# Split-precision convolution passes with the leftover low weights padded to 128 rows, and the vector engine's backward loop of the right/left sweep written out in full

A Trainium2 kernel in raw Bass, reviewed for correctness before it was run.

## The reference

~~~python
import numpy as np
import jax
import jax.numpy as jnp
def _softmax(x, axis=-1):
    return jax.nn.softmax(x, axis=axis)
def _gelu(x):
    return jax.nn.gelu(x, approximate=True)
def _silu(x):
    return jax.nn.silu(x)
def _sigmoid(x):
    return jax.nn.sigmoid(x)
def _layernorm(x, axis=-1, eps=1e-5):
    m = jnp.mean(x, axis=axis, keepdims=True)
    v = jnp.var(x, axis=axis, keepdims=True)
    return (x - m) / jnp.sqrt(v + eps)
def _scatter_add(tgt, idx, src, axis=0):
    return tgt.at[idx].add(src)
def _segment_sum(src, seg, n):
    return jax.ops.segment_sum(src, seg, n)
kernel_name = 'mk_conv_preact_d4_conv_nchw48_1a3fe1'
def setup_inputs(seed: int = 0):
    np.random.seed(seed)
    _w = jnp.asarray
    def _rec_inputs():
        import jax
        import jax.numpy as jnp
        _gk = jax.random.key(seed)
        x = -0.0004039 + 1 * jax.random.normal(jax.random.fold_in(_gk, 1), (4, 48, 256, 256), jnp.float32)
        return x
    x = _rec_inputs()
    def _L0_conv_setup():
        import jax, jax.numpy as jnp
        import numpy as np
        from jax import lax
        NUM_HEADS = 1
        DN = ('NCHW', 'OIHW', 'NCHW')
        EPS = 1e-12
        def _l2_normalize(t):
            n = jnp.sqrt(jnp.sum(t * t, axis=-1, keepdims=True))
            return t / jnp.maximum(n, EPS)
        key = jax.random.key(seed)
        k0, k1, k2, k3 = jax.random.split(key, 4)
        b, c, h, w = (4, 48, 256, 256)
        x = jax.random.normal(k0, (b, c, h, w), dtype=jnp.float32)
        qkv_w = jax.random.normal(k1, (3 * c, c, 1, 1), dtype=jnp.float32) * 0.05
        dw_w = jax.random.normal(k2, (3 * c, 1, 3, 3), dtype=jnp.float32) * 0.05
        proj_w = jax.random.normal(k3, (c, c, 1, 1), dtype=jnp.float32) * 0.05
        temperature = jnp.ones((NUM_HEADS, 1, 1), dtype=jnp.float32)
        return {'x': x, 'qkv_w': qkv_w, 'dw_w': dw_w, 'proj_w': proj_w, 'temperature': temperature}
    _L0_conv_all = _L0_conv_setup()
    _L0_conv_in = {k: v for k, v in _L0_conv_all.items() if k in ('qkv_w', 'dw_w', 'proj_w', 'temperature', )}
    del _L0_conv_all
    def _L1_conv_setup():
        import jax, jax.numpy as jnp
        import numpy as np
        B, C, H, W = (32, 48, 64, 128)
        K = 5
        def _conv1d(x, w, b):
            y = jax.lax.conv_general_dilated(x, w, window_strides=(1,), padding=[(2, 2)], dimension_numbers=('NCH', 'OIH', 'NCH'))
            return y + b[None, :, None]
        key = jax.random.key(seed)
        ks = jax.random.split(key, 7)
        s = 0.02
        return {'x': jax.random.normal(ks[0], (B, C, H, W), dtype=jnp.float32), 'down_w': jax.random.normal(ks[1], (C, C, K), dtype=jnp.float32) * s, 'down_b': jax.random.normal(ks[2], (C,), dtype=jnp.float32) * s, 'right_w': jax.random.normal(ks[3], (C, C, K), dtype=jnp.float32) * s, 'right_b': jax.random.normal(ks[4], (C,), dtype=jnp.float32) * s, 'left_w': jax.random.normal(ks[5], (C, C, K), dtype=jnp.float32) * s, 'left_b': jax.random.normal(ks[6], (C,), dtype=jnp.float32) * s}
    _L1_conv_all = _L1_conv_setup()
    _L1_conv_in = {k: v for k, v in _L1_conv_all.items() if k in ('down_w', 'down_b', 'right_w', 'right_b', 'left_w', 'left_b', )}
    del _L1_conv_all
    def _L2_conv_setup():
        import jax, jax.numpy as jnp
        import numpy as np
        B, C, H, W = (32, 48, 64, 128)
        K = 5
        def _conv1d(x, w, b):
            y = jax.lax.conv_general_dilated(x, w, window_strides=(1,), padding=[(2, 2)], dimension_numbers=('NCH', 'OIH', 'NCH'))
            return y + b[None, :, None]
        key = jax.random.key(seed)
        ks = jax.random.split(key, 7)
        s = 0.02
        return {'x': jax.random.normal(ks[0], (B, C, H, W), dtype=jnp.float32), 'down_w': jax.random.normal(ks[1], (C, C, K), dtype=jnp.float32) * s, 'down_b': jax.random.normal(ks[2], (C,), dtype=jnp.float32) * s, 'right_w': jax.random.normal(ks[3], (C, C, K), dtype=jnp.float32) * s, 'right_b': jax.random.normal(ks[4], (C,), dtype=jnp.float32) * s, 'left_w': jax.random.normal(ks[5], (C, C, K), dtype=jnp.float32) * s, 'left_b': jax.random.normal(ks[6], (C,), dtype=jnp.float32) * s}
    _L2_conv_all = _L2_conv_setup()
    _L2_conv_in = {k: v for k, v in _L2_conv_all.items() if k in ('down_w', 'down_b', 'right_w', 'right_b', 'left_w', 'left_b', )}
    del _L2_conv_all
    def _L3_conv_setup():
        import jax, jax.numpy as jnp
        import numpy as np
        B, C, H, W = (4, 48, 256, 256)
        HID = 96
        P = 8
        def _edffn(x, w_in, w_dw, fft_w, w_out):
            h = jnp.einsum('bchw,oc->bohw', x, w_in)
            h = jax.lax.conv_general_dilated(h, w_dw, window_strides=(1, 1), padding='SAME', feature_group_count=2 * HID, dimension_numbers=('NCHW', 'OIHW', 'NCHW'))
            x1, x2 = jnp.split(h, 2, axis=1)
            h = jax.nn.gelu(x1, approximate=False) * x2
            y = jnp.einsum('bchw,oc->bohw', h, w_out)
            b, c, hh, ww = y.shape
            hn, wn = (-hh % P, -ww % P)
            if hn or wn:
                y = jnp.pad(y, ((0, 0), (0, 0), (0, hn), (0, wn)), mode='reflect')
            Hp, Wp = (hh + hn, ww + wn)
            yp = y.reshape(b, c, Hp // P, P, Wp // P, P).transpose(0, 1, 2, 4, 3, 5)
            f = jnp.fft.rfft2(yp.astype(jnp.float32)) * fft_w
            yp = jnp.fft.irfft2(f, s=(P, P))
            y = yp.transpose(0, 1, 2, 4, 3, 5).reshape(b, c, Hp, Wp)
            return y[:, :, :hh, :ww]
        key = jax.random.key(seed)
        k0, k1, k2, k3, k4 = jax.random.split(key, 5)
        x = jax.random.normal(k0, (B, C, H, W), jnp.float32)
        w_in = jax.random.normal(k1, (2 * HID, C), jnp.float32) * 0.05
        w_dw = jax.random.normal(k2, (2 * HID, 1, 3, 3), jnp.float32) * 0.1
        fft_w = 1.0 + 0.1 * jax.random.normal(k3, (C, 1, 1, P, P // 2 + 1), jnp.float32)
        w_out = jax.random.normal(k4, (C, HID), jnp.float32) * 0.05
        return {'x': x, 'w_in': w_in, 'w_dw': w_dw, 'fft_w': fft_w, 'w_out': w_out}
    _L3_conv_all = _L3_conv_setup()
    _L3_conv_in = {k: v for k, v in _L3_conv_all.items() if k in ('w_in', 'w_dw', 'fft_w', 'w_out', )}
    del _L3_conv_all
    return {
        "x": x,
        "L0_conv_qkv_w": _L0_conv_in["qkv_w"],
        "L0_conv_dw_w": _L0_conv_in["dw_w"],
        "L0_conv_proj_w": _L0_conv_in["proj_w"],
        "L0_conv_temperature": _L0_conv_in["temperature"],
        "L1_conv_down_w": _L1_conv_in["down_w"],
        "L1_conv_down_b": _L1_conv_in["down_b"],
        "L1_conv_right_w": _L1_conv_in["right_w"],
        "L1_conv_right_b": _L1_conv_in["right_b"],
        "L1_conv_left_w": _L1_conv_in["left_w"],
        "L1_conv_left_b": _L1_conv_in["left_b"],
        "L2_conv_down_w": _L2_conv_in["down_w"],
        "L2_conv_down_b": _L2_conv_in["down_b"],
        "L2_conv_right_w": _L2_conv_in["right_w"],
        "L2_conv_right_b": _L2_conv_in["right_b"],
        "L2_conv_left_w": _L2_conv_in["left_w"],
        "L2_conv_left_b": _L2_conv_in["left_b"],
        "L3_conv_w_in": _L3_conv_in["w_in"],
        "L3_conv_w_dw": _L3_conv_in["w_dw"],
        "L3_conv_fft_w": _L3_conv_in["fft_w"],
        "L3_conv_w_out": _L3_conv_in["w_out"],
    }
def reference(x, L0_conv_qkv_w, L0_conv_dw_w, L0_conv_proj_w, L0_conv_temperature, L1_conv_down_w, L1_conv_down_b, L1_conv_right_w, L1_conv_right_b, L1_conv_left_w, L1_conv_left_b, L2_conv_down_w, L2_conv_down_b, L2_conv_right_w, L2_conv_right_b, L2_conv_left_w, L2_conv_left_b, L3_conv_w_in, L3_conv_w_dw, L3_conv_fft_w, L3_conv_w_out):
    import jax
    import jax.numpy as jnp
    def _L0_conv_ref(x, qkv_w, dw_w, proj_w, temperature):
        import jax, jax.numpy as jnp
        import numpy as np
        from jax import lax
        NUM_HEADS = 1
        DN = ('NCHW', 'OIHW', 'NCHW')
        EPS = 1e-12
        def _l2_normalize(t):
            n = jnp.sqrt(jnp.sum(t * t, axis=-1, keepdims=True))
            return t / jnp.maximum(n, EPS)
        b, c, h, w = x.shape
        heads = NUM_HEADS
        qkv = lax.conv_general_dilated(x, qkv_w, (1, 1), 'VALID', dimension_numbers=DN)
        qkv = lax.conv_general_dilated(qkv, dw_w, (1, 1), ((1, 1), (1, 1)), feature_group_count=3 * c, dimension_numbers=DN)
        q, k, v = jnp.split(qkv, 3, axis=1)
        q = q.reshape(b, heads, c // heads, h * w)
        k = k.reshape(b, heads, c // heads, h * w)
        v = v.reshape(b, heads, c // heads, h * w)
        q = _l2_normalize(q)
        k = _l2_normalize(k)
        attn = jax.nn.softmax(jnp.einsum('bhcn,bhdn->bhcd', q, k) * temperature, axis=-1)
        out = jnp.einsum('bhcd,bhdn->bhcn', attn, v).reshape(b, c, h, w)
        return lax.conv_general_dilated(out, proj_w, (1, 1), 'VALID', dimension_numbers=DN)
    def _L1_conv_ref(x, down_w, down_b, right_w, right_b, left_w, left_b):
        import jax, jax.numpy as jnp
        import numpy as np
        B, C, H, W = (32, 48, 64, 128)
        K = 5
        def _conv1d(x, w, b):
            y = jax.lax.conv_general_dilated(x, w, window_strides=(1,), padding=[(2, 2)], dimension_numbers=('NCH', 'OIH', 'NCH'))
            return y + b[None, :, None]
        Bb, Cc, Hh, Ww = x.shape
        def step(w, b):
            def f(carry, inp):
                nxt = inp + _conv1d(carry, w, b)
                return (nxt, nxt)
            return f
        xs = jnp.moveaxis(x, 2, 0)
        d0 = xs[0]
        _, d_rest = jax.lax.scan(step(down_w, down_b), d0, xs[1:])
        D = jnp.concatenate([d0[None], d_rest], 0)
        seq = jnp.concatenate([D[Hh - 3::-1], D[Hh - 1:Hh]], 0)
        u0 = D[Hh - 1]
        _, u_rest = jax.lax.scan(step(down_w, down_b), u0, seq)
        U = jnp.concatenate([u0[None], u_rest], 0)[::-1]
        ws = jnp.moveaxis(jnp.moveaxis(U, 0, 2), 3, 0)
        r0 = ws[0]
        _, r_rest = jax.lax.scan(step(right_w, right_b), r0, ws[1:])
        R = jnp.concatenate([r0[None], r_rest], 0)
        l0 = R[Ww - 1]
        _, l_rest = jax.lax.scan(step(left_w, left_b), l0, R[Ww - 2::-1])
        L = jnp.concatenate([l0[None], l_rest], 0)[::-1]
        return jnp.moveaxis(L, 0, 3)
    def _L2_conv_ref(x, down_w, down_b, right_w, right_b, left_w, left_b):
        import jax, jax.numpy as jnp
        import numpy as np
        B, C, H, W = (32, 48, 64, 128)
        K = 5
        def _conv1d(x, w, b):
            y = jax.lax.conv_general_dilated(x, w, window_strides=(1,), padding=[(2, 2)], dimension_numbers=('NCH', 'OIH', 'NCH'))
            return y + b[None, :, None]
        Bb, Cc, Hh, Ww = x.shape
        def step(w, b):
            def f(carry, inp):
                nxt = inp + _conv1d(carry, w, b)
                return (nxt, nxt)
            return f
        xs = jnp.moveaxis(x, 2, 0)
        d0 = xs[0]
        _, d_rest = jax.lax.scan(step(down_w, down_b), d0, xs[1:])
        D = jnp.concatenate([d0[None], d_rest], 0)
        seq = jnp.concatenate([D[Hh - 3::-1], D[Hh - 1:Hh]], 0)
        u0 = D[Hh - 1]
        _, u_rest = jax.lax.scan(step(down_w, down_b), u0, seq)
        U = jnp.concatenate([u0[None], u_rest], 0)[::-1]
        ws = jnp.moveaxis(jnp.moveaxis(U, 0, 2), 3, 0)
        r0 = ws[0]
        _, r_rest = jax.lax.scan(step(right_w, right_b), r0, ws[1:])
        R = jnp.concatenate([r0[None], r_rest], 0)
        l0 = R[Ww - 1]
        _, l_rest = jax.lax.scan(step(left_w, left_b), l0, R[Ww - 2::-1])
        L = jnp.concatenate([l0[None], l_rest], 0)[::-1]
        return jnp.moveaxis(L, 0, 3)
    def _L3_conv_ref(x, w_in, w_dw, fft_w, w_out):
        import jax, jax.numpy as jnp
        import numpy as np
        B, C, H, W = (4, 48, 256, 256)
        HID = 96
        P = 8
        def _edffn(x, w_in, w_dw, fft_w, w_out):
            h = jnp.einsum('bchw,oc->bohw', x, w_in)
            h = jax.lax.conv_general_dilated(h, w_dw, window_strides=(1, 1), padding='SAME', feature_group_count=2 * HID, dimension_numbers=('NCHW', 'OIHW', 'NCHW'))
            x1, x2 = jnp.split(h, 2, axis=1)
            h = jax.nn.gelu(x1, approximate=False) * x2
            y = jnp.einsum('bchw,oc->bohw', h, w_out)
            b, c, hh, ww = y.shape
            hn, wn = (-hh % P, -ww % P)
            if hn or wn:
                y = jnp.pad(y, ((0, 0), (0, 0), (0, hn), (0, wn)), mode='reflect')
            Hp, Wp = (hh + hn, ww + wn)
            yp = y.reshape(b, c, Hp // P, P, Wp // P, P).transpose(0, 1, 2, 4, 3, 5)
            f = jnp.fft.rfft2(yp.astype(jnp.float32)) * fft_w
            yp = jnp.fft.irfft2(f, s=(P, P))
            y = yp.transpose(0, 1, 2, 4, 3, 5).reshape(b, c, Hp, Wp)
            return y[:, :, :hh, :ww]
        return _edffn(x, w_in, w_dw, fft_w, w_out)
    def _gn(v, G=16, eps=1e-5):
        B_, C_, H_, W_ = v.shape
        g = v.reshape(B_, G, C_ // G, H_, W_)
        m = jnp.mean(g, axis=(2, 3, 4), keepdims=True)
        s = jnp.var(g, axis=(2, 3, 4), keepdims=True)
        return ((g - m) / jnp.sqrt(s + eps)).reshape(v.shape)
    def _ln_c(v, eps=1e-6):
        m = jnp.mean(v, axis=1, keepdims=True)
        s = jnp.var(v, axis=1, keepdims=True)
        return (v - m) / jnp.sqrt(s + eps)
    def _ln_t(v, eps=1e-5):
        m = jnp.mean(v, axis=-1, keepdims=True)
        s = jnp.var(v, axis=-1, keepdims=True)
        return (v - m) / jnp.sqrt(s + eps)
    def _to_tokens(v):
        B_, C_, H_, W_ = v.shape
        return v.reshape(B_, C_, H_ * W_).transpose(0, 2, 1)
    def _from_tokens(t, like):
        B_, C_, H_, W_ = like.shape
        return t.transpose(0, 2, 1).reshape(B_, C_, H_, W_)
    x = x + _L0_conv_ref(_gn(x), L0_conv_qkv_w, L0_conv_dw_w, L0_conv_proj_w, L0_conv_temperature)
    x = x + _L1_conv_ref(_gn(x), L1_conv_down_w, L1_conv_down_b, L1_conv_right_w, L1_conv_right_b, L1_conv_left_w, L1_conv_left_b)
    x = x + _L2_conv_ref(_gn(x), L2_conv_down_w, L2_conv_down_b, L2_conv_right_w, L2_conv_right_b, L2_conv_left_w, L2_conv_left_b)
    x = x + _L3_conv_ref(_gn(x), L3_conv_w_in, L3_conv_w_dw, L3_conv_fft_w, L3_conv_w_out)
    return x
_drawn_inputs = setup_inputs
def setup_inputs(seed=0):
    import zlib
    import numpy as np
    out = dict(_drawn_inputs(seed))
    spreads = {}
    factors = {'L0_conv_qkv_w': 8.0,
     'L0_conv_dw_w': 8.0,
     'L0_conv_proj_w': 8.0,
     'L1_conv_right_b': 4.586,
     'L1_conv_left_b': 4.056,
     'L2_conv_down_b': 3.943,
     'L2_conv_right_b': 7.209,
     'L2_conv_left_b': 5.983,
     'L3_conv_w_in': 8.0,
     'L3_conv_w_dw': 8.0,
     'L3_conv_fft_w': 8.0,
     'L3_conv_w_out': 8.0}
    for name, (base, spread) in spreads.items():
        noise = np.random.default_rng([zlib.crc32(name.encode()), seed]).standard_normal(out[name].shape)
        drawn = base * np.exp(spread * noise) if base else spread * noise
        out[name] = jnp.asarray(drawn.astype(out[name].dtype))
    for name, factor in factors.items():
        out[name] = (out[name] * factor).astype(out[name].dtype)
    return out
~~~

## The kernel before

This version passed the check below.

Parts that the change does not touch are left out, as marked.

~~~python
from contextlib import ExitStack
import numpy as np
import concourse.bass as bass
from concourse import mybir
F32 = mybir.dt.float32
F32R = mybir.dt.float32r
ACT = mybir.ActivationFunctionType
ALU = mybir.AluOpType
AX_X = mybir.AxisListType.X
B, C, H, W = 4, 48, 256, 256
C2 = 2 * C
BLK = 16
NB = H // BLK
HALF = BLK // 2
SUB = HALF * HALF
TILE = NB * 4 * B * SUB // 2
PAIRS = W // 2
PITCH = PAIRS + 2
GROUPS = 16
GN_EPS = 1e-5
L2_EPS = 1e-12
HID = 96
NSTAT = 4 * NB
class Phase:
# ... lines 25 to 27 left out
    def __enter__(self):
        self.ctx.__enter__()
        return self
    def __exit__(self, *a):
        self.ctx.__exit__(*a)
# ... lines 33 to 35 left out
    def sb(self, name, shape, dt=F32):
        return self.ctx.enter_context(self.nc.sbuf_tensor(f"{self.name}_{name}", shape, dt))
    def ps(self, name, shape=(128, 512)):
        return self.ctx.enter_context(self.nc.psum_tensor(f"{self.name}_{name}", list(shape), F32))
    def sem(self, name):
        self.sems.append(self.nc.alloc_semaphore(f"{self.name}_{name}"))
        return self.sems[-1]
    def block(self):
        self.passed = self.sem("passed")
        return self.ctx.enter_context(self.nc.Block())
    def hold(self, eng, sem, value):
        eng.wait_ge(sem, value)
        eng.sem_inc(self.passed, 1)
def row_block(t, hb):
    return t[hb].rearrange("wb hp wp c b s -> (wp c) (wb hp) (b s)")
def col_block(t, wb, hp, wp):
    return t[:, wb, hp, wp].rearrange("hb c b s -> c hb (b s)")
def step_view(tile, slow, r, b0, nb):
    v = tile.rearrange("p (k q b i j) -> p k q b i j", k=NB, q=2, b=B, i=HALF)
    v = v[:, :, r % 2, b0:b0 + nb]
    v = v[:, :, :, r // 2, :] if slow else v[:, :, :, :, r // 2]
    return v.rearrange("p k b j -> p b k j")
def stats_phase(nc, src, stats):
    with Phase(nc, "st") as ph:
# ... lines 60 to 82 left out
def stats_of(nc, tile, stats, b, part, n):
    v = tile[:, :].rearrange("p (k b s) -> p k b s", b=B, s=SUB)
    per = 2 * NB // 4
    return nc.vector.bn_stats(stats[:, b, bass.ds(n * 4 + part, 1), :].rearrange("p a s -> p (a s)"),
                              v[:, part * per:(part + 1) * per, b, :])
def norm_phase(nc, stats, group_avg, scale, shift, taps=()):
# ... lines 89 to 141 left out
RING = 2
DEPTH = 4
CHAINS = 2
ROW = B * PAIRS
TURN = H - 1
LAST = NB - 2
STEPS = 2 * H - 1
class Chain:
# ... lines 150 to 162 left out
    def line(self, t):
        return self.sums[t % DEPTH][0:C2, ROW // 2:ROW // 2 + ROW]
    def half_line(self, t, c):
        return self.sums[t % DEPTH][0:C2, ROW // 2 * (1 + c):ROW // 2 * (2 + c)]
    def high_of(self, t, b0, nb):
        return self.high[0:C2, t % RING, b0:b0 + nb, 1:1 + PAIRS]
    def low_of(self, t, b0, nb):
        return self.low[0:C2, t % RING, b0:b0 + nb, 1:1 + PAIRS]
    def clear(self, pool):
        g = self.nc.gpsimd
# ... lines 173 to 269 left out
def by_column(v):
    return v
def by_sub_block(v):
    return v.rearrange("p b (k j) -> p b k j", j=HALF)
def down_up_phase(nc, src, taps, scale, shift, down, dst):
    with Phase(nc, "du") as ph:
# ... lines 276 to 322 left out
        def _(act):
            def result(k, r):
                return step_view(wide[k][:, :], False, BLK - 1 - r, 0, B)
            def back(i, first=False):
                for k in range(2):
                    m = 2 * i + k
# ... lines 329 to 340 left out
            with act.Fori(0, NB // 2) as i:
                for k in range(2):
                    act.wait_ge(loaded[k], 16 * i + 16)
                    v = wide[k][:, :].rearrange("p (k b s) -> p k b s", b=B, s=SUB)
                    for b in range(B):
                        nc.scalar.activation(v[:, :, b], v[:, :, b], ACT.Identity, bias=shift[:, b:b + 1],
                                             scale=scale[:, b:b + 1]).then_inc(normed, 1)
            back(0, first=True)
            with act.Fori(1, NB // 2) as i:
                back(i)
        @block.tensor
        def _(pe):
# ... lines 353 to 355 left out
        def _(dve):
            def there(i, first=False):
                for k in range(2):
# ... lines 359 to 361 left out
                    for r in range(BLK):
                        for c in range(CHAINS):
                            if r == 0:
                                dve.wait_ge(normed, B * n + 2 * c + 2)
                            ch.add(dve, BLK * n + r, r, c, step_view(wide[k][:, :], True, r, 2 * c, 2),
                                   lines[k][:, r, 2 * c:2 * c + 2, :], by_sub_block)
            def back(i, first=False, last=False):
                for k in range(2):
                    m = 2 * i + k
# ... lines 371 to 390 left out
            dve.wait_ge(kept, 1)
            back(0, first=True)
            with dve.Fori(1, NB // 2 - 1) as i:
                back(i)
            back(NB // 2 - 1, last=True)
        @block.gpsimd
        def _(pool):
            ch.clear(pool)
            with pool.Fori(0, NB // 2) as i:
                for k in range(2):
                    for r in range(BLK):
                        for c in range(CHAINS):
                            ch.take_rest(pool, BLK * (2 * i + k) + r, r, c, lines[k][:, r, 2 * c:2 * c + 2, :])
            def back(i, lines_of):
                for r in range(lines_of):
                    for c in range(CHAINS):
                        ch.take_rest(pool, H + BLK * i + r, r, c, state[:, r % DEPTH, 2 * c:2 * c + 2, :])
            with pool.Fori(0, NB - 1) as i:
                back(i, BLK)
            back(NB - 1, BLK - 1)
PX_PARTS = 4
MEASURE_FROM = 3
REPACK_FROM = 4
def right_left_phase(nc, src, taps_right, taps_left, right, dst, residual, stats, patches=None):
    with Phase(nc, "rl") as ph:
        wide = [ph.sb(f"wide{k}", [C2, TILE]) for k in range(2)]
        lines = [ph.sb(f"lines{k}", [C2, BLK, B, PAIRS]) for k in range(2)]
        results = [ph.sb("wide2", [C2, TILE])] + wide
        state = ph.sb("state", [C2, DEPTH, B, PAIRS])
        px = [ph.sb(f"px{k}", [C2, 64 // PX_PARTS, 128]) for k in range(2)] if patches is not None else None
# ... lines 421 to 430 left out
        def pieces(t, n, tile):
            v4 = tile[:, :].rearrange("p (k q s) -> p k q s", q=2, s=B * SUB)
            return [(col_block(t, n, hp, wp), v4[hp * C:(hp + 1) * C, :, wp]) for hp in range(2) for wp in range(2)]
        @block.sync
        def _(sp):
# ... lines 436 to 440 left out
            def load_residual(m):
                for d, s in pieces(residual, NB - 1 - m, results[m % 3]):
                    sp.dma_start(s, d).then_inc(whole[m % 3], 16)
            def load_back(m):
# ... lines 445 to 449 left out
            def store_back(m):
                sp.wait_ge(placed, BLK * m + BLK)
                for d, s in pieces(dst, NB - 1 - m, results[m % 3]):
                    sp.dma_start(d, s).then_inc(back_out[m % 3], 16)
            def store_patches(m, q):
                if patches is None:
                    return
                sp.wait_ge(px_made, PX_PARTS * m + q + 1)
                n = NB - 1 - m
# ... lines 459 to 503 left out
        def _(act):
# ... lines 505 to 519 left out
            def repack(m, n):
# ... lines 521 to 523 left out
                if n % 4 == 0 and PX_PARTS * m + q >= 2:
                    act.wait_ge(px_stored[q % 2], 32 * ((PX_PARTS * m + q) // 2))
                v = results[m % 3][:, :].rearrange("p (k q b e i j) -> p k q b e i j", k=NB, q=2, b=B, e=2, i=HALF // 2)
                o = px[q % 2][:, :, :].rearrange("p (j q) (b k e) -> p q b e k j", q=2, b=B, e=2)
                ins_ = nc.scalar.copy(o[:, w, :, e], v[:, :, w, :, e, q].rearrange("p k b j -> p b k j"))
# ... lines 529 to 543 left out
        def _(pe):
            ch.plain_there(pe, taps_right)
            ch.filled_back(pe, taps_left)
        @block.vector
        def _(dve):
            def there(i, first=False):
                for k in range(2):
                    n = 2 * i + k
                    dve.wait_ge(loaded[k], 64 * i + 64)
                    if not first:
                        dve.wait_ge(stored[k], 16 * i)
                    for r in range(BLK):
                        for c in range(CHAINS):
                            ch.add(dve, BLK * n + r, r, c, step_view(wide[k][:, :], True, r, 2 * c, 2),
                                   lines[k][:, r, 2 * c:2 * c + 2, :], by_sub_block)
            def measure(m, n, tile):
                if n == 0:
                    dve.wait_ge(placed, BLK * m + BLK)
                last = stats_of(nc, tile, stats, n // 4, n % 4, m)
                if n == BLK - 1:
                    last.then_inc(measured, 1)
            def back(m, tile_of, start=0):
                for r in range(BLK):
                    if r >= start:
                        for c in range(CHAINS):
                            ch.split(dve, TURN + BLK * m + r, TURN + r, c)
                    if tile_of and (r >= MEASURE_FROM or tile_of(2) is not None):
                        d, n = (1, r - MEASURE_FROM) if r >= MEASURE_FROM else (2, BLK + r - MEASURE_FROM)
                        measure(m - d, n, tile_of(d))
            there(0, first=True)
            with dve.Fori(1, NB // 2) as i:
                there(i)
            back(0, None, start=1)
            back(1, lambda d: results[0] if d == 1 else None)
            for m in (2, 3):
                back(m, lambda d: results[(m - d) % 3])
            with dve.Fori(0, 4) as i:
                for j in range(3):
                    back(3 * i + 4 + j, lambda d: results[(4 + j - d) % 3])
            for n in range(BLK * NB - BLK - MEASURE_FROM, BLK * NB):
                measure(n // BLK, n % BLK, results[n // BLK % 3])
        @block.gpsimd
        def _(pool):
            def place(m, tile, count, first=False):
                pool.wait_ge(whole[tile], 64 * count + 64)
                for r in range(BLK):
                    if first and r == 0:
                        for c in range(CHAINS):
                            pool.wait_ge(ch.stepped[c], H)
                        row = lines[1][:, BLK - 1]
                    else:
                        pool.wait_ge(ch.copied, BLK * m + r)
                        row = state[:, (TURN + r) % DEPTH]
                    at = step_view(results[tile][:, :], False, BLK - 1 - r, 0, B)
                    nc.gpsimd.tensor_tensor(at, at, by_sub_block(row), ALU.add).then_inc(placed, 1)
            ch.clear(pool)
            with pool.Fori(0, NB // 2) as i:
                for k in range(2):
                    for r in range(BLK):
                        for c in range(CHAINS):
                            ch.take_rest(pool, BLK * (2 * i + k) + r, r, c, lines[k][:, r, 2 * c:2 * c + 2, :])
            place(0, 0, 0, first=True)
            with pool.Fori(0, 5) as i:
                for j in range(3):
                    place(3 * i + 1 + j, (1 + j) % 3, i + (1 + j) // 3)
STRIP = 8
NSTRIP = H // STRIP
SLOTS = 2
QK_COLS = 256
LEFT = 2 * C2 - 128
LEAD = 2
class RowStream:
    def __init__(self, nc, ph, src, scale, shift, per, plain=False, raws=2):
# ... lines 617 to 622 left out
        self.full = {q: [ph.sb(f"full_{q}{k}", [128, self.rows, PITCH], F32R) for k in range(SLOTS)]
                     for q in ("high", "low")}
        self.left = [ph.sb(f"left{k}", [128, self.rows, PITCH], F32R) for k in range(SLOTS)]
        self.zero = ph.sb("zero", [C2, PITCH])
        self.raw_in = [ph.sem(f"raw_in{k}") for k in range(raws)]
# ... lines 628 to 635 left out
    def loads_of(self, k):
        return len(range(k, NB, self.raws))
    def load(self, sp, b, hb):
        k = hb % self.raws
# ... lines 640 to 652 left out
    def sync_batch(self, sp, b, before_load, between, last):
        n = self.rows * PITCH - 1
        for u in range(NSTRIP):
            for q, made, done in (("high", self.rounded, self.next_high), ("low", self.rest, self.next_low)):
                self.ph.hold(sp, made, AHEAD + NSTRIP * b + u + 1)
                full = self.full[q][u % SLOTS][:, :, :].rearrange("p r j -> p (r j)").bitcast(F32)
                left = self.left[u % SLOTS][:, :, :].rearrange("p r j -> p (r j)").bitcast(F32)
                at = 0 if q == "high" else LEFT
                sp.dma_start(full[C2:128, 0:n], full[0:128 - C2, 1:n + 1]).then_inc(done[u % SLOTS], 16)
                sp.dma_start(left[at + C - (128 - C2):at + LEFT, 1:n + 1], full[C:C2, 0:n]).then_inc(done[u % SLOTS], 16)
                sp.dma_start(left[at:at + C - (128 - C2), 0:n], full[128 - C2:C, 1:n + 1]).then_inc(done[u % SLOTS], 16)
            if u % 2 == 0:
                before_load(b, u // 2)
# ... lines 666 to 673 left out
    def norm(self, act, b, hb):
        nc, k = self.nc, hb % 2
        scale, shift = self.scale[:, bass.ds(b, 1)], self.shift[:, bass.ds(b, 1)]
        if hb == NB:
            nc.scalar.copy(self.block[1 - k][:, BLK + 1, :], self.zero[:, :]).then_inc(self.whole, 1)
            return
        kr = hb % self.raws
        raw = self.raw[kr][:, :].rearrange("p (k q i j) -> p k q i j", k=NB, q=2, i=HALF)
# ... lines 682 to 721 left out
        for s in {id(x): x for x in (self.summed, self.rounded, self.rest)}.values():
            pool.sem_inc(s, AHEAD)
    def pool_batch(self, pool, b, quiet=None):
        g = self.nc.gpsimd
        for u in range(NSTRIP):
            k, at = u // 2 % 2, STRIP * (u % 2)
            if self.plain:
                rows = self.block[k][:, at:at + self.rows, :]
            else:
                rows = self.sums4[:, :, :]
                self.wait_rows(pool, b, u)
                if quiet is not None:
                    self.ph.hold(pool, quiet, 2 * (NSTRIP * b + u) + 1)
                self.ph.hold(pool, self.rounded, AHEAD + NSTRIP * b + u)
                self.ph.hold(pool, self.rest, AHEAD + NSTRIP * b + u)
                d = [self.block[k][:, at + i:at + i + STRIP - 1:2, :] for i in range(4)]
                for t, (x, y, op) in enumerate(((0, 2, ALU.subtract), (1, 2, ALU.add), (2, 1, ALU.subtract),
                                                (1, 3, ALU.subtract))):
                    last = g.tensor_tensor(self.sums4[:, 4 * t:4 * t + 4, :], d[x], d[y], op)
                last.then_inc(self.summed, 1)
                self.ph.hold(pool, self.summed, AHEAD + NSTRIP * b + u + 1)
            self.ph.hold(pool, self.rounded, AHEAD + NSTRIP * b + u + 1)
            if quiet is not None:
                self.ph.hold(pool, quiet, 2 * (NSTRIP * b + u) + 2)
            g.tensor_tensor(self.full["low"][u % SLOTS][0:C2, :, :], rows,
                            self.full["high"][u % SLOTS][0:C2, :, :], ALU.subtract).then_inc(self.rest, 1)
    def wait_conved(self, eng, b, g):
        eng.wait_ge(self.conved, self.lead + self.per * NSTRIP * b + g + 1)
    def wait_high(self, pe, b, u):
        pe.wait_ge(self.next_high[u % SLOTS], 48 * (NSTRIP // SLOTS) * b + 48 * (u // SLOTS) + 48)
    def wait_low(self, pe, b, u):
        pe.wait_ge(self.next_low[u % SLOTS], 48 * (NSTRIP // SLOTS) * b + 48 * (u // SLOTS) + 48)
    def passes(self, u, full_high, full_low, left_twice, left_low):
        high, low, left = self.full["high"][u % SLOTS], self.full["low"][u % SLOTS], self.left[u % SLOTS]
        return ((high, full_high, 128), (high, full_low, 128), (left, left_low, LEFT),
                (low, full_high, 128), (left, left_twice, 128))
LOW_FROM = 3
PASSES = 5
AHEAD = 3
def tap_of(ab, dh, pi, po):
    if ab == 0:
        return 3 * dh + 1 + pi - po
    return {(0, 1): 3 * dh + 2, (1, 0): 3 * dh}.get((pi, po))
TILES6 = [(ab, dh, po) for ab in range(2) for dh in range(3) for po in range(2)]
def kernels_phase(nc, p, names):
    rows = {"qk": ("qkv_w", "dw_w", 0), "v": ("qkv_w", "dw_w", 2 * C), "x1": ("w_in", "w_dw", 0), "x2": ("w_in", "w_dw", HID)}
    with_v = names == ("qk",)
    with Phase(nc, "kn") as ph:
        every = names + ("v",) * with_v
        size = {n: C if n == "v" else HID for n in every}
        w1 = {n: ph.sb(f"w1_{n}", [size[n], C2]) for n in every}
        dw = {n: ph.sb(f"dw_{n}", [size[n], 9]) for n in every}
        scaled = {n: p["v_taps"] if n == "v" else ph.sb(f"scaled_{n}", [HID, len(TILES6), C2]) for n in every}
        width = 4 * C2 if "x1" in names else QK_COLS
        rows3 = ph.sb("rows3", [C2, 2, 3, width])
        rows4 = ph.sb("rows4", [C2, 2, 4, width])
        half = ph.sb("half", [C2, 2, width])
        full_high, full_low, left_twice, left_low = p["w_hid" if "x1" in names else "w_qk"]
        shifted = {q: ph.sb(f"shifted_{q}", [C2, 4, width], F32R) for q in ("high", "low")}
        combined, padded, spread = ph.sem("combined"), ph.sem("padded"), ph.sem("spread")
        sums = [ph.ps(f"sum{k}") for k in range(4)]
        loaded, made, multiplied, copied = ph.sem("loaded"), ph.sem("made"), ph.sem("multiplied"), ph.sem("copied")
        block = ph.block()
        @block.sync
        def _(sp):
            for n in every:
                w, d, at = rows[n]
                for pi in range(2):
                    sp.dma_start(w1[n][:, pi * C:(pi + 1) * C], p[w][at:at + size[n]]).then_inc(loaded, 16)
                sp.dma_start(dw[n][:, :], p[d][at:at + size[n]]).then_inc(loaded, 16)
            sp.wait_ge(combined, 5)
            top = 128 - C2
            for d, s in ((full_high[C2:128], shifted["high"][0:top]), (full_low[C2:128], shifted["low"][0:top]),
                         (left_twice[0:LEFT], shifted["high"][top:C2]), (left_twice[LEFT:128], shifted["high"][top:C2]),
                         (left_low[0:LEFT], shifted["low"][top:C2])):
                sp.dma_start(d.bitcast(F32), s.bitcast(F32)).then_inc(spread, 16)
            sp.wait_ge(spread, 80)
        @block.vector
        def _(dve):
            if not "x1" in names:
                nc.vector.memset(rows3[:, :, :, 2 * HID:], 0.0).then_inc(padded, 1)
                dve.wait_ge(padded, 1)
            dve.wait_ge(loaded, 3 * len(every) * 16)
            for n in every:
                for j, (ab, dh, po) in enumerate(TILES6):
                    for pi in range(2):
                        t = tap_of(ab, dh, pi, po)
                        o = scaled[n][:, j, pi * C:(pi + 1) * C]
                        if t is None:
                            ins = nc.vector.memset(o, 0.0)
                        else:
                            ins = nc.vector.tensor_scalar(o, w1[n][:, pi * C:(pi + 1) * C], dw[n][:, t:t + 1], None, ALU.mult)
                ins.then_inc(made, 1)
            i = 0
            for n in names:
                for ab, dh, po in TILES6:
                    dve.wait_ge(multiplied, i + 1)
                    s = sums[i % 4][0:C2, 0:HID]
                    if n == "qk":
                        ins = nc.vector.tensor_copy(rows3[:, ab, dh, po * HID:(po + 1) * HID], s)
                    else:
                        w3, x = rows3[:, ab, dh], int(n == "x2")
                        if po == 0:
                            ins = nc.vector.tensor_copy(w3[:, 128 * x:128 * x + HID], s)
                        else:
                            nc.vector.tensor_copy(w3[:, 128 * x + HID:128 * x + 128], s[:, 0:32])
                            ins = nc.vector.tensor_copy(w3[:, 256 + 64 * x:256 + 64 * x + 64], s[:, 32:HID])
                    ins.then_inc(copied, 1)
                    i += 1
            dve.wait_ge(copied, i)
            g0, g1, g2 = (rows3[:, :, dh, :] for dh in range(3))
            v = nc.vector
            v.tensor_copy(rows4[:, :, 0, :], g0)
            v.tensor_copy(rows4[:, :, 3, :], g2)
            v.tensor_tensor(half[:, :, :], g0, g2, ALU.add).then_inc(combined, 1)
            dve.wait_ge(combined, 1)
# ... lines 838 to 841 left out
            dve.wait_ge(combined, 3)
            parts = ((rows4[:, 0], full_high[0:C2], full_low[0:C2]), (rows4[:, 1], shifted["high"][:], shifted["low"][:]))
            for whole, high, _ in parts:
                last = v.tensor_copy(high, whole)
# ... lines 846 to 861 left out
def gram_phase(nc, src, scale, shift, weights, gram):
    with Phase(nc, "qk") as ph:
        NP = STRIP // 2
# ... lines 865 to 873 left out
        NPB = H // 2
        BODY = NPB // 4
        @block.sync
        def _(sp):
            rs.sync(sp, lambda b, hb: rs.wait_normed(sp, b, hb))
        @block.scalar
        def _(act):
# ... lines 881 to 943 left out
                    if n % BODY == 1 and n > BODY:
                        fold(n // BODY - 1)
                fold(3)
def attention_phase(nc, p, gram, w_v):
    with Phase(nc, "at") as ph:
        sq, diag, norm, rn = (ph.sb(n, [HID, HID]) if n == "sq" else ph.sb(n, [HID, 1]) for n in ("sq", "diag", "norm", "rn"))
        dk = ph.sb("dk", [HID, C])
        temp = ph.sb("temp", [C, 1])
        logit, prob, attn = (ph.sb(n, [C, C]) for n in ("logit", "prob", "attn"))
        top, total, inv = (ph.sb(n, [C, 1]) for n in ("top", "total", "inv"))
        proj_t, mixed = ph.sb("proj_t", [C, C]), ph.sb("mixed", [C, C])
        pl, pm = ph.ps("pl"), ph.ps("pm")
        pk = [ph.ps(f"pk{k}") for k in range(3)]
        loaded, vec, root, prod, expd = (ph.sem(n) for n in ("loaded", "vec", "root", "prod", "expd"))
        whole = [ph.sb(f"whole{b}", [C2, len(TILES6), C]) for b in range(B)]
        full_high, full_low, left_twice, left_low = w_v
        shifted = {q: ph.sb(f"shifted_{q}", [C2, B, len(TILES6) // 2, C], F32R) for q in ("high", "low")}
        rounded, rest, spread = ph.sem("rounded"), ph.sem("rest"), ph.sem("spread")
        block = ph.block()
        NV = 13
        TILES = len(TILES6)
        @block.sync
        def _(sp):
            sp.dma_start(temp[:, :], p["temperature"].to_broadcast([C, 1])).then_inc(loaded, 16)
            sp.dma_start(proj_t[:, :], p["proj_t"]).then_inc(loaded, 16)
            sp.wait_ge(rest, B)
            top = 128 - C2
            for d, s in ((full_high[C2:128], shifted["high"][0:top]), (full_low[C2:128], shifted["low"][0:top]),
                         (left_twice[0:LEFT], shifted["high"][top:C2]), (left_twice[LEFT:128], shifted["high"][top:C2]),
                         (left_low[0:LEFT], shifted["low"][top:C2])):
                sp.dma_start(d.bitcast(F32), s.bitcast(F32)).then_inc(spread, 16)
            sp.wait_ge(spread, 80)
        @block.vector
        def _(dve):
            dve.wait_ge(loaded, 32)
            for b in range(B):
                v = NV * b
                nc.vector.tensor_tensor(sq[:, :], gram[:, b, :], p["ident"][:, :], ALU.mult).then_inc(vec, 1)
                dve.wait_ge(vec, v + 1)
                nc.vector.reduce_sum(diag[:, :], sq[:, :], AX_X).then_inc(vec, 1)
                dve.wait_ge(root, b + 1)
                nc.vector.tensor_scalar(sq[:, 0:1], norm[:, :], L2_EPS, None, ALU.max).then_inc(vec, 1)
                dve.wait_ge(vec, v + 3)
                nc.vector.reciprocal(rn[:, :], sq[:, 0:1]).then_inc(vec, 1)
                dve.wait_ge(vec, v + 4)
                nc.vector.tensor_scalar(dk[:, :], p["ident"][:, C:C2], rn[:, :], None, ALU.mult).then_inc(vec, 1)
                dve.wait_ge(prod, 3 * b + 1)
                nc.vector.tensor_scalar(logit[:, :], pl[0:C, 0:C], rn[0:C, :], temp[:, :], ALU.mult, ALU.mult)\
                  .then_inc(vec, 1)
                dve.wait_ge(vec, v + 6)
                nc.vector.reduce_max(top[:, :], logit[:, :], AX_X).then_inc(vec, 1)
                dve.wait_ge(vec, v + 7)
                nc.vector.tensor_scalar(logit[:, :], logit[:, :], top[:, :], None, ALU.subtract).then_inc(vec, 1)
                dve.wait_ge(expd, b + 1)
                nc.vector.reduce_sum(total[:, :], prob[:, :], AX_X).then_inc(vec, 1)
                dve.wait_ge(vec, v + 9)
                nc.vector.reciprocal(inv[:, :], total[:, :]).then_inc(vec, 1)
                dve.wait_ge(vec, v + 10)
                nc.vector.tensor_scalar(attn[:, :], prob[:, :], inv[:, :], None, ALU.mult).then_inc(vec, 1)
                dve.wait_ge(prod, 3 * b + 2)
                nc.vector.tensor_copy(mixed[:, :], pm[0:C, 0:C]).then_inc(vec, 1)
                dve.wait_ge(prod, 3 * b + 3)
                for j in range(3):
                    ins = nc.vector.tensor_copy(
                        whole[b][:, 4 * j:4 * j + 4, :], pk[j][0:C2, 0:4 * C].rearrange("p (t n) -> p t n", t=4))
                ins.then_inc(vec, 1)
            for b in range(B):
                dve.wait_ge(vec, NV * (b + 1))
                nc.vector.tensor_copy(full_high[0:C2, b], whole[b][:, 0:6, :])
                nc.vector.tensor_copy(shifted["high"][:, b], whole[b][:, 6:12, :]).then_inc(rounded, 1)
                dve.wait_ge(rounded, b + 1)
                nc.vector.tensor_tensor(full_low[0:C2, b], whole[b][:, 0:6, :], full_high[0:C2, b], ALU.subtract)
                nc.vector.tensor_tensor(shifted["low"][:, b], whole[b][:, 6:12, :], shifted["high"][:, b], ALU.subtract)\
                    .then_inc(rest, 1)
# ... lines 1018 to 1036 left out
def value_phase(nc, src, scale, shift, w_v, dst, stats):
    with Phase(nc, "va") as ph:
        NG = 2
        NGB = NG * NSTRIP
        rs = RowStream(nc, ph, src, scale, shift, NG, plain=True, raws=4)
        sums = [ph.ps(f"sum{k}") for k in range(4)]
        stored = [ph.sem(f"stored{k}") for k in range(4)]
        current = [ph.sb(f"w_{q}", [k, len(TILES6) // 2, C], F32R) for q, k in WEIGHTS]
        measured, w_set = ph.sem("measured"), ph.sem("w_set")
        added = ph.sem("added")
        block = ph.block()
        @block.sync
        def _(sp):
# ... lines 1050 to 1060 left out
            def store_before(b, hb):
                if hb >= 1:
                    store(b, hb - 1)
            rs.sync(sp, before_load, lambda b: store(b, NB - 1), store_before)
            for k in range(4):
                sp.wait_ge(stored[k], 16 + 64 * B)
# ... lines 1067 to 1078 left out
        def _(pe):
            with pe.Fori(0, B) as b:
                pe.wait_ge(w_set, len(WEIGHTS) * (b + 1))
                for g in range(NGB):
                    u, hp = g // NG, g % NG
# ... lines 1084 to 1123 left out
def gated_phase(nc, p, src, scale, shift, mixed):
    with Phase(nc, "gf") as ph:
        NH = 2 * NSTRIP
        NC = 2 * C
        G = W // 32
        TILES = (2, 0, 1)
        HN = 2 * PAIRS
# ... lines 1131 to 1224 left out
        def _(dve):
# ... lines 1226 to 1242 left out
            with dve.Fori(0, B) as b:
                for h in range(NH):
# ... lines 1245 to 1260 left out
                    def hid(t, lo, hp):
                        w = t[u % 2][lo:128, :, :].rearrange("p g (w h x) -> p (g w) h x", w=2, h=2)[:, :, hp]
                        return w.rearrange("p a (i j) -> p i a j", j=HALF)[:, 2 * j:2 * j + 2]
                    def px(t, lo, hp):
                        return t[lo:128, hp, :].rearrange("p (i a j) -> p i a j", i=2, j=HALF)
                    dve.wait_ge(gelued, 2 * NH * b + 2 * h + 2)
                    dve.wait_ge(taken, 3 + 3 * NH * b + 3 * h + 3)
# ... lines 1268 to 1274 left out
QS = 4
QB = NSTRIP // QS
FREQ = 8 * 5
def filter_phase(nc, p, mixed, patches, out):
    with Phase(nc, "fi") as ph:
        N = B * H // 8 * W // 32
# ... lines 1281 to 1298 left out
        QN = 4
# ... lines 1300 to 1364 left out
        def _(dve):
            def mask(c, k):
                dve.wait_ge(built, 2 + c + 1)
                dve.wait_ge(filtered, QN * c + QN)
                nc.vector.tensor_tensor(mat[k][:, :], pmat[k][:, :], same[:, :], ALU.mult).then_inc(masked, 1)
            def add(i, k):
                c = 2 * i + k
                dve.wait_ge(res_in[k], 16 * i + 16)
                dve.wait_ge(stored[k], 16 * i + 16)
                for n in range(QN):
                    po, half = n // 2, n % 2
                    dve.wait_ge(filtered, 2 * QN + QN * c + n + 1)
                    for bb in range(2):
                        b = 2 * half + bb
                        r = res[k][:, po, :].rearrange("p (g b q s) -> p b q g s", g=W // 32, b=B, q=QB)[:, b]
                        z = sums[n][:, bb * 256:bb * 256 + 256].rearrange("p (q g s) -> p q g s", q=QB, g=W // 32)
                        d = o[k][:, po, b * 256:b * 256 + 256].rearrange("p (q g s) -> p q g s", q=QB, g=W // 32)
                        ins = nc.vector.tensor_tensor(d, z, r, ALU.add)
                    ins.then_inc(added, 1)
            dve.sem_inc(masked, 2)
            dve.sem_inc(filtered, 2 * QN)
            dve.sem_inc(added, 4)
            for k in range(2):
                dve.sem_inc(stored[k], 16)
            dve.wait_ge(consts, 80)
            mask(0, 0)
            with dve.Fori(0, C // 2 - 1) as i:
                mask(2 * i + 1, 1)
                add(i, 0)
                mask(2 * i + 2, 0)
                add(i, 1)
            mask(C - 1, 1)
            add(C // 2 - 1, 0)
            add(C // 2 - 1, 1)
WEIGHTS = (("full_high", 128), ("full_low", 128), ("left_twice", 128), ("left_low", LEFT))
def build(nc, p, out):
    dram = {n: nc.dram_tensor(n, [NB, NB, 2, 2, C, B, SUB], F32).ap() for n in ("x1", "x2", "up", "x3")}
    down = nc.dram_tensor("down", [C2, H, B, PAIRS], F32).ap()
    right = nc.dram_tensor("right", [C2, W, B, PAIRS], F32).ap()
    mixed = nc.dram_tensor("mixed", [128, C2, QB * B, W // 32 * QS], F32).ap()
    patches = nc.dram_tensor("patches", [C, 2, 2, 32, 2, W // 32, B * H // 8], F32).ap()
    with Phase(nc, "all") as ph:
        ident, group_avg = ph.sb("ident", [HID, HID]), ph.sb("group_avg", [C2, C2])
        stats = ph.sb("stats", [C2, B, NSTAT, 6])
        scale, shift = ph.sb("scale", [C2, B]), ph.sb("shift", [C2, B])
        p["ident_dram"], p["ident"] = p["ident"], ident
        consts_phase(nc, ((ident, p["ident_dram"]), (group_avg, p["group_avg"])))
        with Phase(nc, "l0") as l0:
            p["w_qk"] = [l0.sb(f"w_qk_{q}", [k, 4, QK_COLS], F32R) for q, k in WEIGHTS]
            p["v_taps"] = l0.sb("v_taps", [C, len(TILES6), C2])
            gram = l0.sb("gram", [HID, B, HID])
            w_v = [l0.sb(f"w_v_{q}", [k, B, len(TILES6) // 2, C], F32R) for q, k in WEIGHTS]
            kernels_phase(nc, p, ("qk",))
            stats_phase(nc, p["x"], stats)
            norm_phase(nc, stats, group_avg, scale, shift)
            gram_phase(nc, p["x"], scale, shift, p["w_qk"], gram)
            attention_phase(nc, p, gram, w_v)
            value_phase(nc, p["x"], scale, shift, w_v, dram["x1"], stats)
        for layer, src, dst in ((1, dram["x1"], dram["x2"]), (2, dram["x2"], dram["x3"])):
            with Phase(nc, "sw") as sw:
                t = {n: [sw.sb(f"{n}_{q}", [C2 + 1, 3, C2], F32R) for q in ("high", "low")]
                     for n in ("down", "right", "left")}
                norm_phase(nc, stats, group_avg, scale, shift, [(p[f"{n}_taps{layer}"], *t[n]) for n in t])
                down_up_phase(nc, src, t["down"], scale, shift, down, dram["up"])
                right_left_phase(nc, dram["up"], t["right"], t["left"], right, dst, src, stats,
                                 patches if layer == 2 else None)
        norm_phase(nc, stats, group_avg, scale, shift)
        with Phase(nc, "l3") as l3:
            p["w_hid"] = [l3.sb(f"w_hid_{q}", [k, 4, 4 * C2], F32R) for q, k in WEIGHTS]
            kernels_phase(nc, p, ("x1", "x2"))
            gated_phase(nc, p, dram["x3"], scale, shift, mixed)
# ... lines 1436 to 1445 left out
def sweep_taps(w, bias):
# ... lines 1447 to 1453 left out
    for po in range(2):
        t[C2, 1, po * C:(po + 1) * C] = bias
    return t
def waves():
    m = np.arange(128)
# ... lines 1459 to 1471 left out
    return win.astype(np.float32), wout.astype(np.float32), np.tile(same, (1, 4))
def kernel(**inputs):
# ... lines 1474 to 1483 left out
    for layer in (1, 2):
        for n in ("down", "right", "left"):
            a[f"{n}_taps{layer}"] = sweep_taps(g[f"L{layer}_conv_{n}_w"], g[f"L{layer}_conv_{n}_b"])
    a["w_in"] = g["L3_conv_w_in"]
# ... lines 1488 to 1503 left out
    p = {k: nc.dram_tensor(f"in_{k}", v.shape, F32, kind="ExternalInput").ap() for k, v in a.items()}
    out = nc.dram_tensor("out", (C, 128, 2, B * H // 8 * W // 32), F32, kind="ExternalOutput").ap()
    build(nc, p, out)
    r = run_bass_kernel_spmd(nc, [{f"in_{k}": v for k, v in a.items()}], core_ids=[0])
    y = r.results[0]["out"].reshape(C, 2, 2, 4, 2, 4, 2, B, QB, W // 32, QS)
    return y.transpose(7, 0, 8, 10, 3, 2, 9, 1, 4, 5, 6).reshape(B, C, H, W)
~~~

## The change

The change makes all five passes of the split-precision convolution contract over the full 128 partitions. The `left_low` weights grow from 64 to 128 rows, and their upper 64 rows are set to zero in `kernels_phase` and `attention_phase`, so the extra rows add nothing to the product. Separately, the vector engine's backward loop in `right_left_phase` is unrolled in Python for blocks 2 to 15, in place of two unrolled blocks and a hardware loop of four trips.

~~~diff
--- before.py
+++ after.py
@@ -574,13 +574,10 @@
             with dve.Fori(1, NB // 2) as i:
                 there(i)
             back(0, None, start=1)
             back(1, lambda d: results[0] if d == 1 else None)
-            for m in (2, 3):
+            for m in range(2, NB):
                 back(m, lambda d: results[(m - d) % 3])
-            with dve.Fori(0, 4) as i:
-                for j in range(3):
-                    back(3 * i + 4 + j, lambda d: results[(4 + j - d) % 3])
             for n in range(BLK * NB - BLK - MEASURE_FROM, BLK * NB):
                 measure(n // BLK, n % BLK, results[n // BLK % 3])
         @block.gpsimd
         def _(pool):
@@ -752,9 +749,9 @@
     def wait_low(self, pe, b, u):
         pe.wait_ge(self.next_low[u % SLOTS], 48 * (NSTRIP // SLOTS) * b + 48 * (u // SLOTS) + 48)
     def passes(self, u, full_high, full_low, left_twice, left_low):
         high, low, left = self.full["high"][u % SLOTS], self.full["low"][u % SLOTS], self.left[u % SLOTS]
-        return ((high, full_high, 128), (high, full_low, 128), (left, left_low, LEFT),
+        return ((high, full_high, 128), (high, full_low, 128), (left, left_low, 128),
                 (low, full_high, 128), (left, left_twice, 128))
 LOW_FROM = 3
 PASSES = 5
 AHEAD = 3
@@ -797,11 +794,12 @@
                 sp.dma_start(d.bitcast(F32), s.bitcast(F32)).then_inc(spread, 16)
             sp.wait_ge(spread, 80)
         @block.vector
         def _(dve):
+            nc.vector.memset(left_low[LEFT:128].bitcast(F32), 0.0).then_inc(padded, 1)
             if not "x1" in names:
                 nc.vector.memset(rows3[:, :, :, 2 * HID:], 0.0).then_inc(padded, 1)
-                dve.wait_ge(padded, 1)
+                dve.wait_ge(padded, 2)
             dve.wait_ge(loaded, 3 * len(every) * 16)
             for n in every:
                 for j, (ab, dh, po) in enumerate(TILES6):
                     for pi in range(2):
@@ -974,8 +972,9 @@
                 sp.dma_start(d.bitcast(F32), s.bitcast(F32)).then_inc(spread, 16)
             sp.wait_ge(spread, 80)
         @block.vector
         def _(dve):
+            nc.vector.memset(left_low[LEFT:128].bitcast(F32), 0.0)
             dve.wait_ge(loaded, 32)
             for b in range(B):
                 v = NV * b
                 nc.vector.tensor_tensor(sq[:, :], gram[:, b, :], p["ident"][:, :], ALU.mult).then_inc(vec, 1)
@@ -1395,9 +1394,9 @@
                 add(i, 1)
             mask(C - 1, 1)
             add(C // 2 - 1, 0)
             add(C // 2 - 1, 1)
-WEIGHTS = (("full_high", 128), ("full_low", 128), ("left_twice", 128), ("left_low", LEFT))
+WEIGHTS = (("full_high", 128), ("full_low", 128), ("left_twice", 128), ("left_low", 128))
 def build(nc, p, out):
     dram = {n: nc.dram_tensor(n, [NB, NB, 2, 2, C, B, SUB], F32).ap() for n in ("x1", "x2", "up", "x3")}
     down = nc.dram_tensor("down", [C2, H, B, PAIRS], F32).ap()
     right = nc.dram_tensor("right", [C2, W, B, PAIRS], F32).ap()
~~~

## The check

The check is the build for the chip, then a run in the instruction-level simulator with its race detector on. The run must end, and the outputs must be finite and agree with the reference within bounds. The ways it can end:

A. it passes
B. a data race: two accesses to the same memory (SBUF, PSUM or DRAM) that nothing orders, a PSUM bank conflict among them
C. a semaphore race: a wait that different increments can meet, or an increment or clear that is not ordered with a wait and can change what the wait sees
D. deadlock or hang: instructions wait on each other for ever, whether the build finds the cycle, the simulator stops, or the run times out
E. NaN or inf turns up in an output or on the way
F. wrong values: finite, but they differ from the reference by more than the check allows
G. a read of memory that was never written or still holds another tile's data, or an access out of bounds
H. the build refuses the kernel: no space, an operand or instruction that the hardware rules do not allow, or a check of the builder such as low-precision accumulation
I. the chip stops the program with an error

## The review, before the run

**Unrolled backward sweep.** The old code ran m = 2, 3 and then `3 * i + 4 + j` for i in 0..3 and j in 0..2, which is 4 to 15. The new `range(2, NB)` gives the same fourteen blocks in the same order. The index `(m - d) % 3` equals `(4 + j - d) % 3` because 3i vanishes modulo 3. Each lambda is called inside its own iteration, so late binding of `m` is harmless. Waits on `placed` and steps of `split` keep their values, now as constants. The tail `measure` loop is unchanged. Safe.

**Weight tiles.** `left_low` occupies the same bytes per partition with 64 or 128 rows, so space does not change. The memset writes rows 64..127 and the DMA writes `left_low[0:LEFT]`, rows 0..63, so they are disjoint. The F32 bitcast matches the way the DMAs already write these tiles. In `attention_phase` the memset has no increment, but later vector increments and the end of the block stand between it and `value_phase`. `current` takes its sizes from `WEIGHTS`, so it grows too.

**`padded`.** For "qk" there are two increments and the wait is now 2. For "x1"/"x2" there is one increment and no wait. That is untidy, but later vector increments, such as those to `combined`, follow it in program order. Low risk.

**The moving data of the widened pass.** `left[u % SLOTS]` holds two things. In `sync_batch`, `at = 0 if q == "high" else LEFT`, so the leftover high rows land in partitions 0..63 and the leftover low rows in 64..127. The high transfers increment `next_high`. The low ones are issued only after `rest` and increment `next_low`.

The passes are high/full_high, high/full_low, left/left_low, low/full_high, left/left_twice. `LOW_FROM = 3` fits a scheme in which passes 0 to 2 run after `wait_high` and `wait_low` comes before pass 3. The tensor engine's loop is not shown, but this constant has no other evident meaning. With 64 rows, pass 2 touched only the high half of `left`, so `wait_high` was enough.

With 128 rows, pass 2 also reads partitions 64..127. For strip 0, `wait_high` is satisfied by `next_high[0]` = 48, which is three transfers of 16. That value says nothing about the two low transfers into `left[0][64:80]` and `left[0][80:128]`. Those need Pool's subtraction (`.then_inc(self.rest, 1)`) and then the wait on `rest` in SP. Pool starts the subtraction at the same `rounded` count that releases the high transfers, so the low transfers can be in flight when pass 2 runs. The DMA page of the Trainium skill says that only the full completion count shows the data has landed, and nothing here waits for the low count before pass 2. `LOW_FROM` was not changed.

Zero weights do not remove the access. On strip 0 the upper half may also still be unwritten, and NaN times zero is NaN. On strip u ≥ 2 the stale rows are finite, so the value would be harmless, but the read stays unordered with the new write. Reuse in the other direction looks safe: the rounding of strip u should wait for `conved` of strip u − 2, and that comes after all five passes.

The first phase to meet this is `gram_phase`. `value_phase` and `gated_phase` share `passes`.

**Numerics.** With settled data the added rows contribute exact zeros.

Least trust: `(left, left_low, 128)` standing before `LOW_FROM`. The unordered pair is the tensor engine's read and the SP queue's write of `left[64:128]`. An unwritten read or a NaN could be reported first if the matmul runs before the low transfers are issued. The rough timing favours transfers already issued: Pool's 16 × 130 element subtraction takes about as long as the high transfers, and two passes precede pass 2.

Chances: A 7%, B 60%, C 3%, D 1%, E 11%, F 3%, G 12%, H 3%, I 0%.

Forecast: B

## The result

The version read memory that it had not written, or went out of bounds.

~~~text
RuntimeError: Attempt to read data for sbuf tensor qk868_left0 (id: 49) accessed memory that's partially uninitialized
~~~

## The repair

A later version passed the same check. Against the failing version:

~~~diff
--- before.py
+++ after.py
@@ -744,21 +744,21 @@
                             self.full["high"][u % SLOTS][0:C2, :, :], ALU.subtract).then_inc(self.rest, 1)
     def wait_conved(self, eng, b, g):
         eng.wait_ge(self.conved, self.lead + self.per * NSTRIP * b + g + 1)
     def wait_high(self, pe, b, u):
         pe.wait_ge(self.next_high[u % SLOTS], 48 * (NSTRIP // SLOTS) * b + 48 * (u // SLOTS) + 48)
     def wait_low(self, pe, b, u):
         pe.wait_ge(self.next_low[u % SLOTS], 48 * (NSTRIP // SLOTS) * b + 48 * (u // SLOTS) + 48)
     def passes(self, u, full_high, full_low, left_twice, left_low):
         high, low, left = self.full["high"][u % SLOTS], self.full["low"][u % SLOTS], self.left[u % SLOTS]
-        return ((high, full_high, 128), (high, full_low, 128), (left, left_low, 128),
-                (low, full_high, 128), (left, left_twice, 128))
-LOW_FROM = 3
+        return ((high, full_high, 128), (high, full_low, 128), (low, full_high, 128),
+                (left, left_twice, 128), (left, left_low, 128))
+LOW_FROM = 2
 PASSES = 5
 AHEAD = 3
 def tap_of(ab, dh, pi, po):
     if ab == 0:
         return 3 * dh + 1 + pi - po
     return {(0, 1): 3 * dh + 2, (1, 0): 3 * dh}.get((pi, po))
 TILES6 = [(ab, dh, po) for ab in range(2) for dh in range(3) for po in range(2)]
 def kernels_phase(nc, p, names):
     rows = {"qk": ("qkv_w", "dw_w", 0), "v": ("qkv_w", "dw_w", 2 * C), "x1": ("w_in", "w_dw", 0), "x2": ("w_in", "w_dw", HID)}
~~~

## Why

**The fault.** The change turned `(left, left_low, LEFT)` into `(left, left_low, 128)` in `passes` and left `LOW_FROM = 3` as it was. The pass stayed at index 2, among the passes that run after `wait_high` alone.

The tile in the message, `qk868_left0`, is slot 0 of `left` in `gram_phase`, whose phase name is "qk". Two sets of transfers fill that tile, as `at = 0 if q == "high" else LEFT` shows. With `LEFT` = 2·96 − 128 = 64, the high set writes partitions 0..15 and 16..63. The low set writes 64..79 and 80..127.

For strip 0 of batch 0, `wait_high` asks `next_high[0]` for 48. That is three high transfers at 16 each: one into `full[C2:128]` and two into `left[0:64]`. No low transfer adds to this semaphore. The low set goes out only when SP passes its hold on `rest`, at count 3 + 0 + 1 = 4. Pool raises that count at the end of its subtraction, and the low set counts into `next_low[0]`.

The 64-row pass read only partitions 0..63, which `wait_high` covers. The 128-row pass also reads partitions 64..127. On the first use of slot 0 these had not all been written, so the simulator stopped the read as "partially uninitialized".

The failing read belongs to strip 0 of batch 0. Every later strip on slot 0 comes after strip 0's pass 4, `(left, left_twice, 128)`, which reads all 128 rows behind `wait_low`. The zeros now stored in `left_low[LEFT:128]` do not help, because a matmul reads the data rows it is given whatever the weights are.

The runs point to the upper half. The version before read rows 0..63 of `left` ahead of the low wait and all 128 rows after it, and passed. The repaired version reads all 128 rows only after the low wait, and passed. The loop that applies `LOW_FROM` is not printed. Its meaning is inferred from the pass order in both passing versions: 3 when `(low, full_high, 128)` stood at index 3, and 2 when it stands at index 2.

**The repair.** It moves `(left, left_low, 128)` to the end and sets `LOW_FROM = 2`. Only `(high, full_high, 128)` and `(high, full_low, 128)` now precede `wait_low`, and of the strip's data both read only the high tile. The two edits belong together. With the new order and `LOW_FROM` still 3, `(low, full_high, 128)` at index 2 would run before the low data is awaited (not run). Setting `LOW_FROM = 2` and keeping the old order should also be enough (not run).

This is a cure. The wide read now waits for `next_low`, which counts the transfers that write those rows. It also orders the read on later strips, where the rows hold an older strip's values while new ones are being written.

The repair leaves these parts of the change alone, and they passed with it: the unrolled `for m in range(2, NB)`, both memsets of `left_low[LEFT:128]`, the `padded` count and the new width in `WEIGHTS`.

**Not settled.** The message does not say whether the low transfers were still unissued or already in flight at the read. It does not say which matmul of the pass was stopped, or whether the race detector would have reported the same pair had the read been allowed.

## On a chip

No chip run is shown. By the code, the early rows meet zero weights, so finite leftovers add nothing, but a NaN or infinity pattern left in those bytes at the first use of a slot would spoil the sums. The DMA page of the Trainium skill supports the missing order: data has surely landed only at the transfer's full completion count, and that pass did not wait for the low transfers' count.

## The review in hindsight

The review named the cause and chose another letter. The step that found it was comparing the partitions the widened pass reads with what `next_high[0]` = 48 covers, and noting that `LOW_FROM` had not moved.

The slip is in choosing the symptom: "The rough timing favours transfers already issued". For a tile never written before, what matters is whether the bytes have been written when they are read. By the review's own estimate Pool's subtraction takes about as long as the high transfers. The low set would then start at about the time pass 0 may start. Against that stood only the two passes before pass 2.

The review also said that Pool starts the subtraction at the `rounded` count that releases the high transfers. Between that hold and the subtraction stands `self.ph.hold(pool, quiet, 2 * (NSTRIP * b + u) + 2)`, which can only delay the low set in a phase that passes `quiet`.

The review did write that on strip 0 the upper half "may also still be unwritten". On the first use of each slot that is the first thing a read can trip over, so G deserved more than 12%.

## What to carry to other kernels

When an operand is widened, list which transfer fills each added partition and check that the wait before the read counts that transfer. Zero weights on the added rows do not remove the read of the data they multiply. If passes are split by a constant such as `LOW_FROM`, work out again which side each pass belongs on when its rows change. For an unordered read, look first at the first use of each slot: there it can show up as an unwritten read.
